# A change to a kernel

A Trainium2 kernel in raw Bass. Each change is traced through the code before it is run; then its result is given, and at the end why.

## The inputs

From the reference program:

~~~python
kernel_name = 'mk_xattn_seq_d4_seqx_r4_67b0c2'
~~~

The reference program's inputs, by name, type and shape:

~~~text
x: float32 [32, 128, 1024]
ctx_4096: float32 [32, 128, 1024]
mask_Bx1x4096_ff1: float32 [32, 1, 1024]
L0_xattn_W_in: float32 [384, 128]
L0_xattn_b_in: float32 [384]
L0_xattn_W_out: float32 [128, 128]
L0_xattn_b_out: float32 [128]
L1_xattn_W_in: float32 [384, 128]
L1_xattn_b_in: float32 [384]
L1_xattn_W_out: float32 [128, 128]
L1_xattn_b_out: float32 [128]
L2_xattn_W1: float32 [6, 6]
L2_xattn_g1: float32 [6]
L2_xattn_b1: float32 [6]
L2_xattn_W2: float32 [3, 6]
L2_xattn_g2: float32 [3]
L2_xattn_b2: float32 [3]
L2_xattn_W3: float32 [1, 3]
L2_xattn_g3: float32 [1]
L2_xattn_b3: float32 [1]
L3_xattn_W_in: float32 [384, 128]
L3_xattn_b_in: float32 [384]
L3_xattn_W_out: float32 [128, 128]
L3_xattn_b_out: float32 [128]
~~~

## The kernel

This version passes the check below. Parts that the changes do not touch are left out, as marked.

~~~python
import itertools
from contextlib import ExitStack
import numpy as np
import concourse.bass as bass
from concourse import mybir
F32 = mybir.dt.float32
BF16 = mybir.dt.bfloat16
U16 = mybir.dt.uint16
ALU = mybir.AluOpType
ACT = mybir.ActivationFunctionType
AX = mybir.AxisListType
N, C, T = 32, 128, 1024
# ... lines 13 to 20 left out
LAYERS = 3
KEY_BUFS = 3
BPB = 2
# ... lines 24 to 26 left out
PAIRS = T // (2 * CHUNK)
BSTEPS = LAYERS * PAIRS
STEPS = BPB * BSTEPS
# ... lines 30 to 36 left out
SQUARE_AT, SPLIT_AT, MASK_AT = 5, 17, 20
# ... lines 38 to 42 left out
LOW_AT, TABLE_AT, HIGH_AT, OWN_AT = 4, 5, 11, 12
LOW_OUT_AT, LOW_IN_AT = 5, 6
HOT_AT, FETCH_AT, SELECT_AT = 8, 10, 12
APART_AT, R2_AT, YX_AT, ABS_AT, RATIO_AT, ANGLE_AT, TURN_AT, SPH_AT = 34, 36, 39, 41, 42, 44, 46, 47
TAIL = SPH_AT + 1
GROUPS = 32
NF = NT * GROUPS
# ... lines 50 to 53 left out
def real(i, r, per):
    return not isinstance(i, int) or 0 <= i * per + r < BODY * per
def uses_of_step(i, s):
    uses = []
    u, w = s // BSTEPS, s // PAIRS
    if real(i, s, STEPS):
        for h in XX_AT.get(s % BSTEPS, ()):
            if real(i, u + 1, BPB):
                uses.append(("xx", u + 1, h))
        part = s % PAIRS - 2
        if part >= 0 and real(i, w + 1, PASSES):
            uses.append((PARTS[part][0], w + 1, PARTS[part][1]))
    r = s - LAG_O
    if real(i, r, STEPS) and r % 4 == 3:
# ... lines 68 to 96 left out
def at_least(i, count, before):
    return max(count, before) if isinstance(i, int) else count
def flat(ap):
    return ap.rearrange("p a b -> p (a b)")
START = 1
# ... lines 102 to 104 left out
def attention_and_neighbours(nc, dram, keep):
    with ExitStack() as es:
# ... lines 107 to 111 left out
        def sem(name):
            counts.append(es.enter_context(nc.semaphore(name)))
            return counts[-1]
# ... lines 115 to 118 left out
        neg3 = sb("neg3", [3, 1])
# ... lines 120 to 128 left out
        mask = sb("mask", [128, BPB, T])
# ... lines 130 to 133 left out
        mask_row = sb("mask_row", [3, BPB, T], BF16)
# ... lines 135 to 154 left out
        nbr_t = sb("nbr_t", [128, NF], U16)
        high_u = sb("high_u", [128, NF], U16)
        high = sb("high", [128, NF, 2], BF16)
        iota8 = sb("iota8", [128, 8], BF16)
        turns = sb("turns", [128, 2])
        oh_b = sb("oh_b", [128, NF, 8], BF16)
# ... lines 161 to 167 left out
        apart = sb("apart", [128, 3, NF])
        sqr = sb("sqr", [128, 3, NF])
        r2 = sb("r2", [128, 2, NF])
        r2m = sb("r2m", [128, 2, NF])
        root = sb("root", [128, 2, NF])
        good = sb("good", [128, 2, NF])
        degen = sb("degen", [128, 2, NF])
        yy = sb("yy", [128, 2, NF])
        xx = sb("xx", [128, 2, NF])
        big, ratio = sqr[:, 0:2, :], apart[:, 0:2, :]
        angle = sb("angle", [128, 2, NF])
        hot, ay, ax, flag, sph = low_all, r2, r2m, r2, angle
        turn, quarter, down_sign, left_sign, left_half = good, degen, yy, xx[:, 1, :], xx[:, 0, :]
# ... lines 181 to 190 left out
        mask_in = [sem(f"mask_in{u}") for u in range(BPB)]
# ... lines 192 to 199 left out
        mask_row_ready = sem("mask_row_ready")
        keys_in = [sem(f"keys_in{b}") for b in range(KEY_BUFS)]
        bias_ready = sem("bias_ready")
        scored = sem("scored")
# ... lines 204 to 225 left out
        low_step = sem("low_step")
        low_ready = sem("low_ready")
        high_pair = sem("high_pair")
        high_ready = sem("high_ready")
# ... lines 230 to 244 left out
        root_ready = sem("root_ready")
        degen_ready = sem("degen_ready")
        signs_ready = sem("signs_ready")
        yx_step = sem("yx_step")
        yx_ready = sem("yx_ready")
# ... lines 250 to 255 stand in the diff
        sph_ready = sem("sph_ready")
        sph_out = sem("sph_out")
        passed = sem("passed")
        CONSTS = [(ident, dram["ident"]), (pick3, dram["pick3"]), (ones3, dram["ones3"]),
                  (neg3, dram["neg3"]), (half_neg, dram["half_neg"]), (pow_half, dram["pow_half"]), (iota_p, dram["iota_p"]), (iota8, dram["iota8"]), (turns, dram["turns"])]
# ... lines 261 to 263 left out
        def landed(eng, arrivals, i, u):
            eng.wait_ge(arrivals[u % BPB], START + (i + u // BPB + 1) * 16)
# ... lines 266 to 275 left out
        def place(r):
            return (r // PAIRS) % LAYERS, r // BSTEPS
        def y_half(w):
            return w % 2
        def lagging(i, s, at):
            v, rest_of = divmod(s - BSTEPS - at, BSTEPS)
            return v if rest_of == 0 and real(i, v, BPB) else None
        def lagging_tile(i, s, at):
            v, rest_of = divmod(s - BSTEPS - at, BSTEPS)
            if rest_of % SPAN or not real(i, v, BPB):
                return None
            return v, rest_of // SPAN
        def alone(eng):
            eng.sem_inc(passed, 1)
        block = es.enter_context(nc.Block())
        @block.sync
        def _(sp):
            for u in range(BPB):
# ... lines 294 to 303 left out
                sp.dma_start(mask[:, u, :], dram["mask"][u].broadcast_to([128, T])).then_inc(mask_in[u], 16)
                sp.dma_start(xb[:, u, :], dram["x"][u]).then_inc(x_in[u], 16)
            def columns_out(i, ub):
                copied(sp, i, ("xx", ub, 0))
                alone(sp)
                copied(sp, i, ("xx", ub, 1))
                alone(sp)
                sp.wait_ge(table_ready, at_least(i, START + i * BPB + ub - 1, START))
                alone(sp)
                sp.dma_start(dram["half_norms"][i * BPB + ub], vrow[0:1, :]).then_inc(cols_out, 16)
                for c, row in enumerate((0, 2, 1)):
                    sp.dma_start(pts[:, ub % BPB, :].rearrange("p (t c) -> p t c", c=3)[:, :, c],
                                 dram["ctx"][i * BPB + ub][row].rearrange("(t p) -> p t", p=128), allow_slow_non_contiguous=True).then_inc(pts_in[ub % BPB], 16)
            def columns_in(i, ub):
                sp.wait_ge(cols_out, START + (i * BPB + ub + 1) * 16)
                alone(sp)
                sp.wait_ge(pd_copied, at_least(i, START + i * 2 * TILES + 2 * NT * (ub - 1), START))
                alone(sp)
                sp.dma_start(xcol[:, ub % BPB, :], dram["half_norms"][i * BPB + ub, 0].rearrange("(t p) -> p t", p=128), allow_slow_non_contiguous=True).then_inc(cols_in[ub % BPB], 16)
            def keys_of_heads(i, pair):
                w, part = pair // (PAIRS // 2), pair % (PAIRS // 2)
                copied(sp, i, ("k", w, part // 2))
                alone(sp)
                sp.wait_ge(scored, at_least(i, START + i * STEPS + 2 * (pair - KEY_BUFS + 1), START))
                alone(sp)
# ... lines 329 to 337 left out
            def more(i, v):
                return real(i, v + BPB, BPB)
            def step(i, s):
                if real(i, s, STEPS) and s % 2 == 0 and real(i, s // 2 + KEY_BUFS - 1, STEPS // 2):
                    keys_of_heads(i, s // 2 + KEY_BUFS - 1)
                ub = s // BSTEPS + 1
                if real(i, s, STEPS) and real(i, ub, BPB):
                    if s % BSTEPS == COLS_OUT_AT:
                        columns_out(i, ub)
                    if s % BSTEPS == COLS_IN_AT:
                        columns_in(i, ub)
                v = lagging(i, s, 0)
                if v is not None:
                    b = i * BPB + v
                    if more(i, v):
                        sp.wait_ge(pd_ready, START + i * 2 * TILES + 2 * NT * (v + 1))
                        alone(sp)
                        sp.dma_start(ctx[:, v % BPB, :], dram["ctx"][b + BPB]).then_inc(ctx_in[v % BPB], 16)
                    sp.wait_ge(applied[1], START + b + 1)
                    alone(sp)
                    sp.dma_start(dram["x2"][b], xb[:, v % BPB, :]).then_inc(x2_out[v % BPB], 16)
                v = lagging(i, s, 1)
                if v is not None and more(i, v):
                    landed(sp, x2_out, i, v)
                    alone(sp)
                    sp.dma_start(xb[:, v % BPB, :], dram["x"][i * BPB + v + BPB]).then_inc(x_in[v % BPB], 16)
                v = lagging(i, s, LOW_OUT_AT)
                if v is not None:
                    b = i * BPB + v
                    sp.wait_ge(topped, START + (b + 1) * NT)
                    alone(sp)
                    sp.dma_start(dram["nbr"][b], nbr[:, v % BPB, :, :].rearrange("p t k -> p (t k)")).then_inc(nbr_out, 16)
                    sp.wait_ge(low_ready, START + b + 1)
                    alone(sp)
# ... lines 372 to 374 left out
                v = lagging(i, s, 6)
                if v is not None:
                    b = i * BPB + v
                    sp.wait_ge(masked, START + b + 1)
                    alone(sp)
                    sp.dma_start(dram["y3"][b], y_b[:, y_half(LAYERS * v + 2), :]).then_inc(y3_out, 16)
                    if more(i, v):
                        sp.dma_start(mask[:, v % BPB, :], dram["mask"][b + BPB].broadcast_to([128, T])).then_inc(mask_in[v % BPB], 16)
                v = lagging(i, s, OWN_AT)
                if v is not None:
                    b = i * BPB + v
                    sp.wait_ge(apart_ready, START + b)
                    alone(sp)
# ... lines 388 to 391 left out
                v = lagging(i, s, SPH_AT)
                if v is not None:
# ... lines 394 to 396 left out
                    alone(sp)
# ... lines 398 to 402 left out
            alone(sp)
# ... lines 404 to 408 left out
        def _(pe):
# ... lines 410 to 414 left out
            def squares(i, ub, h):
                bank = claim(i, ("xx", ub, h))
                landed(pe, ctx_in, i, ub)
                pe.wait_ge(squared, START + i * BPB + ub + 1)
                pe.matmul(bank, half_neg[:, :], sq[:, h * HALF:(h + 1) * HALF], start=True, stop=True).then_inc(pj_ready, 1)
            def projection(i, name, pw, h):
                pu, pj = pw // LAYERS, pw % LAYERS
                landed(pe, ctx_in, i, pu)
# ... lines 423 to 452 left out
            def step(i, s):
                u, w, p = s // BSTEPS, s // PAIRS, s % PAIRS
                if real(i, s, STEPS):
                    bank = SC[:, s % 2, :]
                    if p == 0:
                        pe.wait_ge(mask_row_ready, START + i * BPB + u + 1)
                        copied(pe, i, ("v", w, 0))
                        copied(pe, i, ("v", w, 1))
                    pe.wait_ge(exped, at_least(i, START + i * STEPS + s - 1, START))
                    pe.wait_ge(keys_in[s // 2 % KEY_BUFS], START + (i * (STEPS // 2 // KEY_BUFS) + s // 2 // KEY_BUFS + 1) * 128)
                    toks = p * 2 * CHUNK
                    for ch in range(2):
                        here = slice(toks + ch * CHUNK, toks + (ch + 1) * CHUNK)
                        pe.matmul(bank[64 * ch:64 * ch + 64, :].rearrange("p (h k) -> p h k", h=H), ones3[:, 0:CHUNK],
                                  mask_row[:, u, here].unsqueeze(1).to_broadcast([3, H, CHUNK]), start=True, stop=False, skip_group_check=True)
# ... lines 468 to 472 left out
                    last.then_inc(scored, 1)
# ... lines 474 to 478 left out
                if real(i, s, STEPS) and s % SPAN < 2:
# ... lines 480 to 487 left out
                if real(i, r, STEPS):
# ... lines 489 to 494 left out
                if real(i, r, STEPS):
# ... lines 496 to 505 left out
                if real(i, r, STEPS) and r % 4 == 3:
                    projected(i, r)
                for e in range(2):
                    at = lagging_tile(i, s, FETCH_AT + e)
                    if at is not None:
# ... lines 511 to 518 left out
        def _(act):
            act.wait_ge(consts_in, START + 16 * NCONST)
            act.wait_ge(zeroed, START + 2)
            act.activation(k_bias[:, :], b_in[:, :, 1], ACT.Identity, scale=DH ** -0.5).then_inc(bias_ready, 1)
# ... lines 523 to 526 left out
            def square(i, ub, first):
                landed(act, ctx_in, i, ub)
                if not first:
                    act.wait_ge(pj_ready, START + use_count(i, ("xx", ub - 1, 1), 1))
                    act.wait_ge(dist_row_ready, START + i * BPB + ub)
                act.activation(sq[:, :], ctx[:, ub % BPB, :], ACT.Square).then_inc(squared, 1)
            def squares(i, ub, h):
                bank, free = produced(i, ("xx", ub, h))
                act.wait_ge(dist_row_ready, START + i * BPB + ub)
                act.wait_ge(cols_out, START + (i * BPB + ub) * 16)
                act.activation(vrow[:, h * HALF:(h + 1) * HALF], bank, ACT.Identity).then_inc(free, 1)
            def projection(i, name, pw, h):
                done = at_least(i, START + i * STEPS + PAIRS * (pw - 1), START)
                if name != "v":
                    act.wait_ge(scored, done)
                    bank, free = produced(i, (name, pw, h))
                    here = slice(h * HALF, (h + 1) * HALF)
                    if name == "q":
                        act.activation(q_t[:, pw % 2, here], bank, ACT.Identity, bias=b_in[:, pw % LAYERS, 0:1]).then_inc(free, 1)
                    else:
                        act.activation(k_t[:, pw % 2, here], bank, ACT.Identity, scale=DH ** -0.5, bias=k_bias[:, pw % LAYERS:pw % LAYERS + 1]).then_inc(free, 1)
# ... lines 548 to 550 left out
                for e in range(2):
                    src = bank[64 * e:64 * e + 64, :].rearrange("p (m d) -> p m d", d=DH)
                    dst = v_b[64 * e:64 * e + 64, pw % 2, 8 * h:8 * h + 8, :].rearrange("p m (g e d) -> p (m g) e d", g=4, e=2)[:, :, e, :]
                    last = act.activation(dst, src, ACT.Identity)
                last.then_inc(free, 1)
            def load_low(i, v, t):
                tile = (i * BPB + v) * NT + t
                act.wait_ge(low_out, START + (i * BPB + v + 1) * 64)
                act.wait_ge(fetched, at_least(i, START + 2 * (tile - 1), START))
                alone(act)
                act.dma_start(low_all[:, t % 2, :], dram["low"][i * BPB + v][t:t + 1].broadcast_to([128, GROUPS * 128])).then_inc(low_in[t % 2], 16)
            def step(i, s):
                u = s // BSTEPS
                if real(i, s, STEPS) and s % BSTEPS == SQUARE_AT and real(i, u + 1, BPB):
# ... lines 565 to 570 left out
                if real(i, s, STEPS) and s % SPAN < 2:
                    tt, h = s // SPAN, s % SPAN
                    act.wait_ge(pd_ready, START + i * 2 * TILES + 2 * tt + h + 1)
                    act.wait_ge(topped, at_least(i, START + i * TILES + tt - DIST_BUFS + 1, START))
                    if tt % NT == 0 and h == 0:
                        landed(act, cols_in, i, u)
                    act.activation(dist[:, tt % DIST_BUFS, h * HALF:(h + 1) * HALF], PD[:, :], ACT.Identity,
                                   bias=xcol[:, u, tt % NT:tt % NT + 1]).then_inc(pd_copied, 1)
                if real(i, s, STEPS):
                    act.wait_ge(maxed, START + i * STEPS + s + 1)
                    act.wait_ge(transposed, at_least(i, START + i * STEPS + s - 3, START))
                    act.wait_ge(recip_ready, at_least(i, START + i * STEPS + s - 1, START))
# ... lines 583 to 587 left out
                if real(i, r, STEPS):
                    act.wait_ge(transposed, START + i * STEPS + r + 1)
                    act.wait_ge(pv_ready, at_least(i, START + i * STEPS + r - 1, START))
                    act.activation(prob_t[:, r % 2, :], PT[:, :], ACT.Identity).then_inc(pt_ready, 1)
                r = s - LAG_PV
                if real(i, r, STEPS):
                    act.wait_ge(pv_ready, START + i * STEPS + r + 1)
                    if r % 4 == 0 and real(i, r - 8, STEPS):
                        act.wait_ge(pj_ready, START + use_count(i, ("y", (r - 8) // PAIRS, ((r - 8) % PAIRS) // 4), 1))
                    act.activation(o_t[:, (r // 4) % 2, (r % 4) * 128:(r % 4 + 1) * 128], OP[:, r % 2, :], ACT.Identity,
                                   bias=b_in[:, (r // PAIRS) % LAYERS, 2:3]).then_inc(o_ready, 1)
                r = s - LAG_LN
                if real(i, r, STEPS) and r % PAIRS == PAIRS - 1 and place(r)[0] < 2:
                    jj, uu = place(r)
                    act.wait_ge(rstd_ready, START + i * 2 * BPB + 2 * uu + jj + 1)
                    act.activation(xb[:, uu % BPB, :], y_b[:, y_half(r // PAIRS), :], ACT.Identity, scale=rstd[:, jj, 1:2], bias=rstd[:, jj, 2:3]).then_inc(applied[jj], 1)
                for e in range(2):
                    at = lagging_tile(i, s, FETCH_AT + e)
                    if at is not None:
                        tile = (i * BPB + at[0]) * NT + at[1]
                        act.wait_ge(fetched, START + 2 * tile + e + 1)
                        act.wait_ge(selected, at_least(i, START + tile - 1, START))
                        act.activation(picked[:, at[1] % 2, e * HALF_G:(e + 1) * HALF_G], G[:, 0:HALF_G], ACT.Identity).then_inc(picked_ready, 1)
                for t in range(2):
                    v = lagging(i, s, LOW_IN_AT + 2 * t)
                    if v is not None:
                        load_low(i, v, t)
                at = lagging_tile(i, s, SELECT_AT)
                if at is not None and at[1] + 2 < NT:
                    load_low(i, at[0], at[1] + 2)
                v = lagging(i, s, APART_AT + 1)
                if v is not None:
                    act.wait_ge(apart_ready, START + i * BPB + v + 1)
                    act.activation(sqr[:, :, :], apart[:, :, :], ACT.Square).then_inc(sqr_ready, 1)
                v = lagging(i, s, R2_AT + 2)
                if v is not None:
# ... lines 624 to 627 left out
                v = lagging(i, s, ABS_AT)
                if v is not None:
                    act.wait_ge(yx_ready, START + i * BPB + v + 1)
                    act.activation(ay[:, :, :], yy[:, :, :], ACT.Abs)
                    act.activation(ax[:, :, :], xx[:, :, :], ACT.Abs).then_inc(abs_ready, 1)
                v = lagging(i, s, ABS_AT + 1)
                if v is not None:
                    b = i * BPB + v
                    act.wait_ge(abs_ready, START + b + 1)
                    act.activation(down_sign[:, :, :], yy[:, :, :], ACT.Sign, scale=SIGN_SCALE, bias=turns[:, 0:1])
# ... lines 638 to 648 stand in the diff
                    act.wait_ge(sph_out, START + (i * BPB + v) * 48)
                    act.activation(angle[:, :, :], ratio[:, :, :], ACT.Arctan).then_inc(angle_ready, 1)
            square(0, 0, True)
            for name, rel, h in FIRST_USES:
                if name == "xx":
# ... lines 654 to 658 left out
        def _(pool):
# ... lines 660 to 664 left out
            def split_row(i, ub, part, prior):
                row = dist_row[:, ub % BPB, :]
                if prior is None:
# ... lines 668 to 670 left out
                alone(pool)
                if part == 0:
                    copied(pool, i, ("xx", ub, 0))
                    copied(pool, i, ("xx", ub, 1))
                    if real(i, ub - BPB, BPB):
                        pool.wait_ge(pd_ready, START + i * 2 * TILES + 2 * NT * (ub - BPB + 1))
                    alone(pool)
                    last = pool.tensor_copy(row[0:96, :], vrow[0:96, :])
                if part == 1:
                    last = pool.tensor_tensor(rest[0:96, :], vrow[0:96, :], row[0:96, :], ALU.subtract)
# ... lines 681 to 684 left out
                if part == 4:
                    last = pool.tensor_tensor(rest[64:96, :], rest[64:96, :], row[64:96, :], ALU.subtract)
                if part == SPLITS:
                    pool.tensor_copy(row[64:96, :], rest[64:96, :]).then_inc(dist_row_ready, 1)
                    pool.wait_ge(dist_row_ready, START + i * BPB + ub + 1)
# ... lines 690 to 697 stand in the diff
                    pr = prob[:, r % 4, :].rearrange("p (h k) -> p h k", h=8)
                    pool.tensor_tensor(pr, pr, row_rec[:, r % 2, :].unsqueeze(2).to_broadcast([128, 8, CHUNK]), ALU.mult).then_inc(normed, 1)
                part = s % BSTEPS - SPLIT_AT
                if real(i, s, STEPS) and 0 <= part <= SPLITS and real(i, u + 1, BPB):
                    split_row(i, u + 1, part, START + i * STEPS + r + 1)
                r = s - LAG_Y
                if real(i, r, STEPS) and r % 4 == 3 and place(r)[0] < 2:
# ... lines 705 to 708 left out
                    if jj == 0:
                        landed(pool, x_in, i, uu)
# ... lines 711 to 714 left out
                if real(i, r, STEPS) and r % PAIRS == PAIRS - 1 and place(r)[0] < 2:
# ... lines 716 to 719 left out
                    alone(pool)
                    pool.tensor_scalar(rstd[:, jj, 0:1], moments[:, jj, 1:2], 1.0, EPS, ALU.mult, ALU.add).then_inc(pool_ln, 1)
                    pool.wait_ge(pool_ln, START + norm * 2 + 1)
                    pool.tensor_tensor(rstd[:, jj, 1:2], rstd[:, jj, 0:1], pow_half[:, :], ALU.pow).then_inc(pool_ln, 1)
                    pool.wait_ge(pool_ln, START + norm * 2 + 2)
                    alone(pool)
                    pool.tensor_scalar(rstd[:, jj, 2:3], moments[:, jj, 0:1], rstd[:, jj, 1:2], -1.0, ALU.mult, ALU.mult).then_inc(rstd_ready, 1)
# ... lines 727 to 732 stand in the diff
                features(i, s)
            def make_table(i, v):
                b = i * BPB + v
                n = 0
                def then(ins):
# ... lines 738 to 741 left out
                    alone(pool)
                pool.wait_ge(fetched, at_least(i, START + (b - 1) * 2 * NT, START))
                pool.wait_ge(pts_in[v % BPB], START + (i + v // BPB + 1) * 48)
                alone(pool)
                src, dst = pts[:, v % BPB, :], table[:, v % BPB, :, :]
                then(pool.tensor_copy(dst[:, 0, :], src))
                then(pool.tensor_tensor(left[:, 0, :], src, dst[:, 0, :], ALU.subtract))
                then(pool.tensor_copy(dst[:, 1, :], left[:, 0, :]))
                then(pool.tensor_tensor(left[:, 1, :], left[:, 0, :], dst[:, 1, :], ALU.subtract))
                pool.tensor_copy(dst[:, 2, :], left[:, 1, :]).then_inc(table_ready, 1)
            def select(i, v, t):
# ... lines 753 to 760 left out
                mine = oh_b[:, t * GROUPS:(t + 1) * GROUPS, :].unsqueeze(3).to_broadcast([128, GROUPS, 8, 3])
                if t == 0:
                    pool.wait_ge(high_ready, START + i * BPB + v + 1)
                pool.wait_ge(picked_ready, START + 2 * tile + 2)
                then(pool.tensor_tensor(view, view, mine, ALU.mult))
# ... lines 766 to 768 left out
            def features(i, s):
                v = lagging(i, s, APART_AT)
                if v is not None:
# ... lines 772 to 774 left out
                    pool.tensor_tensor(apart[:, :, :], rel[:, :, :, :].rearrange("p c t g -> p c (t g)"),
                                       own[:, :, :, :].rearrange("p c t g -> p c (t g)"), ALU.subtract).then_inc(apart_ready, 1)
                v = lagging(i, s, R2_AT)
                if v is not None:
# ... lines 779 to 784 left out
                    alone(pool)
                    pool.tensor_scalar(r2m[:, :, :], r2[:, :, :], TINY, None, ALU.max)
                    pool.tensor_scalar(good[:, :, :], r2[:, :, :], TINY, None, ALU.is_ge).then_inc(good_ready, 1)
                v = lagging(i, s, YX_AT)
                if v is not None:
                    b = i * BPB + v
                    pool.wait_ge(good_ready, START + b + 1)
                    alone(pool)
                    pool.tensor_scalar(degen[:, :, :], good[:, :, :], -1.0, 1.0, ALU.mult, ALU.add).then_inc(degen_ready, 1)
                    pool.tensor_tensor(yy[:, :, :], apart[:, 1:3, :], good[:, :, :], ALU.mult)
                    pool.wait_ge(root_ready, START + b + 1)
                    pool.tensor_tensor(xx[:, 0, :], root[:, 1, :], good[:, 0, :], ALU.mult)
                v = lagging(i, s, YX_AT + 1)
                if v is not None:
                    b = i * BPB + v
                    pool.tensor_tensor(xx[:, 1, :], apart[:, 0, :], good[:, 1, :], ALU.mult).then_inc(yx_step, 1)
                    pool.wait_ge(yx_step, START + b + 1)
                    pool.wait_ge(degen_ready, START + b + 1)
                    alone(pool)
                    pool.tensor_tensor(xx[:, :, :], xx[:, :, :], degen[:, :, :], ALU.add).then_inc(yx_ready, 1)
                v = lagging(i, s, ANGLE_AT)
                if v is not None:
# ... lines 807 to 815 stand in the diff
                if v is not None:
                    b = i * BPB + v
                    pool.wait_ge(turn_step, START + b * TURN_LINKS + 1)
                    alone(pool)
                    pool.tensor_tensor(angle[:, :, :], angle[:, :, :], quarter[:, :, :], ALU.add).then_inc(turn_step, 1)
                    pool.wait_ge(turn_step, START + b * TURN_LINKS + 2)
                    pool.tensor_tensor(angle[:, 1, :], angle[:, 1, :], left_sign[:, :], ALU.mult).then_inc(turn_step, 1)
                    pool.wait_ge(turn_step, START + b * TURN_LINKS + 3)
                    pool.tensor_tensor(angle[:, 1, :], angle[:, 1, :], left_half[:, :], ALU.add).then_inc(turn_step, 1)
                v = lagging(i, s, SPH_AT)
                if v is not None:
                    b = i * BPB + v
                    pool.wait_ge(turn_step, START + b * TURN_LINKS + 4)
                    alone(pool)
# ... lines 830 to 843 stand in the diff
                def counted_before(part, at):
                    first = i * TILES + new
                    ops = [op for group in TOP_PARTS[:part] + (" ".join(TOP_PARTS[part].split()[:at]),) for op in group.split()]
                    ops = sum(op[0] in "MR" and begun or op[0] in "mr" and ended for op in ops)
                    return ops if isinstance(i, int) and first == 0 else first * LINKS - 3 + ops
                def after(what):
                    for p, group in enumerate(TOP_PARTS):
                        if what in group.split():
                            dve.wait_ge(top_step, START + counted_before(p, group.split().index(what) + 1))
                            alone(dve)
                for at, op in enumerate(TOP_PARTS[part].split()):
# ... lines 855 to 859 left out
                    if op == "M0":
                        dve.wait_ge(pd_copied, START + 2 * (i * TILES + tt) + 2)
                        alone(dve)
                    if op == "m2":
                        dve.wait_ge(top_step, START + counted_before(0, 0))
                        alone(dve)
# ... lines 866 to 873 left out
                    else:
                        if t == 0 and k == 0:
                            dve.wait_ge(nbr_out, at_least(i, START + (i * BPB + uu - 1) * 16, START))
                            alone(dve)
                        last = dve.max_index(nbr[:, uu % BPB, t, k * 8:(k + 1) * 8], best, row)
                        if op == "i3":
                            last.then_inc(topped, 1)
            def step(i, s):
                u = s // BSTEPS
                if real(i, s, STEPS):
# ... lines 884 to 891 stand in the diff
                    dve.wait_ge(normed, at_least(i, START + i * STEPS + r - 1, START))
                    dve.reciprocal(row_rec[:, r % 2, :], row_sum[:, r % 2, :]).then_inc(recip_ready, 1)
                r = s - LAG_Y
                if real(i, r, STEPS) and r % 4 == 3:
                    jj, uu = place(r)
# ... lines 897 to 907 left out
                    dve.scalar_tensor_tensor(y_b[:, y_half(r // PAIRS), half], PJ[:, use_parity(i, use), :], b_out[:, jj:jj + 1], mask[:, uu % BPB, half],
                                             ALU.add, ALU.mult).then_inc(pj_free[use_parity(i, use)], 1)
# ... lines 910 to 914 left out
                if real(i, r, STEPS) and r % PAIRS == PAIRS - 1 and place(r)[0] < 2:
# ... lines 916 to 921 left out
                    alone(dve)
                    dve.bn_aggr(moments[:, jj, :], stats[:, :, :]).then_inc(moments_ready, 1)
                r = s - LAG_TOP
                if real(i, r, STEPS) or real(i, r - SPAN, STEPS):
                    neighbours(i, r)
                v = lagging(i, s, LOW_AT)
                if v is not None:
                    indices(i, v)
                v = lagging(i, s, HIGH_AT)
                if v is not None:
                    b = i * BPB + v
                    dve.wait_ge(high_pair, START + b + 1)
                    dve.wait_ge(selected, START + b * NT)
                    wide = [128, NF, 4, 2]
                    dve.tensor_tensor(oh_b[:, :, :].rearrange("p n (m two) -> p n m two", two=2), high[:, :, :].unsqueeze(2).to_broadcast(wide),
                                      iota8[:, :].rearrange("p (m two) -> p m two", two=2).unsqueeze(1).to_broadcast(wide), ALU.is_equal).then_inc(high_ready, 1)
                at = lagging_tile(i, s, HOT_AT)
                if at is not None:
# ... lines 940 to 942 left out
                    alone(dve)
                    dve.tensor_scalar(hot[:, t % 2, :], low_all[:, t % 2, :], iota_p[:, 0:1], None, ALU.is_equal).then_inc(hot_ready, 1)
                v = lagging(i, s, RATIO_AT)
                if v is not None:
                    b = i * BPB + v
                    dve.wait_ge(abs_ready, START + b + 1)
                    dve.tensor_tensor(big[:, :, :], ax[:, :, :], ay[:, :, :], ALU.max).then_inc(big_step, 1)
                    dve.wait_ge(big_step, START + b + 1)
                    alone(dve)
# ... lines 952 to 959 stand in the diff
                def link(ins):
# ... lines 961 to 967 stand in the diff
                here = nbr[:, v % BPB, :, :].rearrange("p t k -> p (t k)")
                dve.tensor_scalar(low_u[:, :], here, 127, None, ALU.bitwise_and)
# ... lines 970 to 978 stand in the diff
LOADS = (0, 4, 12, 20, K)
PARTS_S = 4
SHARE = N * NT // PARTS_S
BN_ROW = (("W1", 36), ("W2", 18), ("W3", 3), ("g1", 6), ("g2", 3), ("g3", 1), ("b1", 6), ("b2", 3), ("b3", 1))
BN_TABLES = (N, ROWS, 3, 128)
BANKS = 7
SERIAL = ["weights"] + [f"{what}{n}" for n in (1, 2, 3) for what in ("local", "mean", "spread", "var_sum", "var", "inv", "gain")]
def batch_norms(nc, dram, keep):
    att = keep["att"]
    with ExitStack() as es:
# ... lines 989 to 992 left out
        def sem(name):
            return es.enter_context(nc.semaphore(name))
        S = sb("sph_rows", [128, 4, K, NF])
# ... lines 996 to 1134 left out
        def _(pool):
            pool.memset(minus_half[:, :], -0.5).then_inc(plink, 1)
            pool.wait_ge(plink, 1)
            for n, (rows, width) in enumerate(((ROWS, 2), (ROWS, 1), (128, 1))):
                wait(pool, f"var{n + 1}")
                pool.tensor_scalar(var_eps[0:rows, 0:width], var[0:rows, 0:width], 1.0, EPS, ALU.mult, ALU.add).then_inc(plink, 1)
# ... lines 1141 to 1143 left out
        def _(act):
            wait(act, "gain1")
            for x in range(PIECES + 3):
                if x < PIECES:
                    if x >= 3:
                        act.wait_ge(z2_ready, x - 2)
                    for half in range(2):
                        act.wait_ge(z1_ready, 2 * PIECES + 2 * x + half + 1)
                        act.activation(h1[:, x % 3, half, :], Z[0:ROWS, 2 * (x % 2) + half, :], ACT.Identity, scale=gain[0][0:ROWS, half:half + 1],
                                       bias=shift[0][0:ROWS, half:half + 1]).then_inc(u1_ready, 1)
                w = x - 3
                if w >= 0:
                    act.wait_ge(z2_seen, w + 1)
                    act.activation(piece(w), Z[0:ROWS, 4 + w % 3, :], ACT.Identity).then_inc(z2_kept, 1)
            wait(act, "gain2")
            for m in range(PAIRS_K + 2):
                if m < PAIRS_K:
                    act.activation(pair(m), pair(m), ACT.Identity, scale=gain[1][0:ROWS, 0:1], bias=shift[1][0:ROWS, 0:1]).then_inc(u2_ready, 1)
                w = m - 2
                if w >= 0:
                    act.wait_ge(z3_ready, w + 1)
                    act.activation(kept(w), Z[:, w % BANKS, :], ACT.Identity).then_inc(z3_kept, 1)
# ... lines 1166 to 1168 left out
            for x in range(PARTS_S):
                mine = att[:, x * SHARE:(x + 1) * SHARE, 0:K].rearrange("p (b t) k -> p b t k", t=NT)
                share = SHARE // NT
                act.activation(mine, by_row[:, x * share:(x + 1) * share], ACT.Identity, scale=gain[2][:, 0:1],
# ... lines 1173 to 1178 left out
        def _(dve):
            n = 0
            def link(ins):
                nonlocal n
                n += 1
                ins.then_inc(dlink, 1)
                dve.wait_ge(dlink, n)
            link(dve.memset(L3[:, :, :, :], 0.0))
            dve.wait_ge(par_in, 16 * 2)
            link(dve.tensor_reduce(w1s[:, :], w1[:, :, 3:6], AX.X, ALU.add))
            link(dve.tensor_tensor(v1[:, :, :], w1[:, :, 0:3], w1[:, :, 3:6], ALU.add))
            link(dve.scalar_tensor_tensor(v1[:, :, :], w1s[:, :].unsqueeze(2).to_broadcast([128, 6, 3]), -1.0 / 3.0, v1[:, :, :], ALU.mult, ALU.add))
            def own_block(dst, spread, src):
                wide = list(spread.shape)
                mine = chan
                for _ in range(len(wide) - 2):
                    mine = mine.unsqueeze(1)
                link(dve.tensor_tensor(spread, src, mine.to_broadcast(wide), ALU.mult))
                link(dve.tensor_reduce(dst, spread, AX.X, ALU.add))
# ... lines 1198 to 1205 left out
            dve.tensor_tensor(L1[:, :, :, :].rearrange("p h j b -> p (h j) b"), delta.unsqueeze(1).to_broadcast(wide),
                              v1c[:, :].unsqueeze(2).to_broadcast(wide), ALU.mult)
            wide = [ROWS, 3, N]
            for half in range(2):
                dve.tensor_tensor(L2[:, half, :, :], delta.unsqueeze(1).to_broadcast(wide),
                                  w2c[:, :, half].unsqueeze(2).to_broadcast(wide), ALU.mult)
            for q in range(4):
                last = dve.tensor_scalar(L3[:, q, q, :], delta, w3c[:, 0:1], None, ALU.mult)
# ... lines 1214 to 1217 left out
            def norm(which, st, rows, width, g, b):
# ... lines 1219 to 1225 left out
                link(dve.tensor_copy(mean[at], SUM[0:rows, 0:width]))
                link(dve.tensor_tensor(off[at], mv[0:rows, 0:width, 0], mean[at], ALU.subtract))
                link(dve.tensor_tensor(off[at], off[at], off[at], ALU.mult))
# ... lines 1229 to 1236 left out
            for x in range(PIECES + 3):
# ... lines 1238 to 1241 left out
                if x < PIECES:
                    dve.wait_ge(u1_ready, 2 * x + 2)
                    u1 = h1[:, x % 3, :, :].rearrange("p h c -> p (h c)")
                    dve.scalar_tensor_tensor(u1, u1, SLOPE, u1, ALU.mult, ALU.max).then_inc(h1_ready, 1)
            norm(2, st2, ROWS, 1, g2c[:, :], b2c[:, :])
            for m in range(PAIRS_K + 2):
                if m < PAIRS_K:
                    dve.wait_ge(u2_ready, m + 1)
                    dve.scalar_tensor_tensor(pair(m), pair(m), SLOPE, pair(m), ALU.mult, ALU.max).then_inc(h2_ready, 1)
# ... lines 1251 to 1258 left out
            for x in range(PARTS_S):
# ... lines 1260 to 1263 left out
                dve.tensor_tensor(att[:, own, 0:K], att[:, own, 0:K], top[:, own].unsqueeze(2).to_broadcast(wide), ALU.subtract).then_inc(lowered, 1)
# ... lines 1265 to 1272 left out
def neighbour_sum(nc, dram, keep):
    with ExitStack() as es:
# ... lines 1275 to 1279 left out
        def sem(name):
            counts.append(es.enter_context(nc.semaphore(name)))
            return counts[-1]
# ... lines 1283 to 1448 left out
        def _(act):
            def weights(b):
                act.wait_ge(at_ready, START + b(1))
                act.activation(at_n[:, :].rearrange("p (n k) -> p n k", k=KP), keep["att"][:, bass.ds(b(NT), NT), :],
                               ACT.Identity).then_inc(copied_in, 1)
            def normalise(b, u):
                act.wait_ge(rstd_ready, START + b(1, 1))
                act.activation(y[:, u, :], y[:, u, :], ACT.Identity, scale=rstd[:, 1:2], bias=rstd[:, 2:3]).then_inc(normed, 1)
            def body(i, u):
# ... lines 1458 to 1461 left out
                act.activation(x2_t[:, u, :, :].rearrange("p t c -> p (t c)"), flat(XT[:, :, :]), ACT.Identity).then_inc(xt_copied, 1)
                for x in range(2 * NT):
# ... lines 1464 to 1469 left out
                    act.activation(dst, src, ACT.Identity).then_inc(dense_copied, 1)
# ... lines 1471 to 1478 left out
        def _(pool):
            start_counts(pool, counts)
            def split_weights(b, u, read_before):
# ... lines 1482 to 1498 left out
                pool.tensor_copy(parts[:, 2], rest[:, 1, :].unsqueeze(2).to_broadcast(wide)).then_inc(at3_ready, 1)
                pool.wait_ge(at3_ready, START + b(1, 1))
            def inverse_deviation(b):
# ... lines 1502 to 1504 left out
                pool.tensor_scalar(rstd[:, 0:1], moments[:, 1:2], 1.0, EPS, ALU.mult, ALU.add).then_inc(pool_ln, 1)
# ... lines 1506 to 1510 left out
                pool.tensor_scalar(rstd[:, 2:3], moments[:, 0:1], rstd[:, 1:2], -1.0, ALU.mult, ALU.mult).then_inc(rstd_ready, 1)
# ... lines 1512 to 1527 left out
        def _(dve):
            dve.wait_ge(consts_in, START + 16 * len(CONSTS))
            def indices(b, u, j):
                n = 0
                def link(ins):
                    nonlocal n
                    n += 1
                    ins.then_inc(dstep, 1)
                    dve.wait_ge(dstep, START + b(D_STEPS, n))
# ... lines 1537 to 1549 left out
            def spread(b, i, u, t):
# ... lines 1551 to 1553 left out
                dve.tensor_tensor(oh_a[:, t % 2, :, :].rearrange("p g (a two) -> p g a two", two=2),
                                  lo2[:, u, t, :, :].unsqueeze(2).to_broadcast(wide),
                                  iota[:, :].rearrange("p (a two) -> p a two", two=2).unsqueeze(1).to_broadcast(wide), ALU.is_equal).then_inc(oh_ready, 1)
            def one_hot_blocks(b):
                wide = [128, 2 * QG, 4, 2]
                dve.tensor_tensor(oh_m[:, :, :, :].rearrange("p h c (m two) -> p (h c) m two", two=2),
                                  hi2[:, :, :, :].rearrange("p h c two -> p (h c) two").unsqueeze(2).to_broadcast(wide),
                                  iota_m[:, :].rearrange("p (m two) -> p m two", two=2).unsqueeze(1).to_broadcast(wide), ALU.is_equal).then_inc(oh_m_ready, 1)
# ... lines 1562 to 1654 left out
def kernel(**inputs):
# ... lines 1656 to 1678 left out
    dram["sph"] = [nc.dram_tensor(f"sph_scratch{c}", (N, 128, NF), F32, kind="Internal").ap() for c in range(3)]
# ... lines 1680 to 1685 left out
~~~

## The check

Each version is built for the chip and then run in the instruction-level simulator with its race detector on. The run must end, and the outputs must be finite and agree with the reference within bounds. A version can fail by a data race, a semaphore race, a deadlock, NaN or inf, wrong values, a read of memory that it has not written, or a refusal by the build. The simulator fills memory that was never written with NaN and refuses most reads of bytes that still belong to an earlier tile.

## Change 1, to the kernel above

~~~diff
--- before.py
+++ after.py
@@ -250,6 +250,10 @@
         abs_ready = sem("abs_ready")
         big_step = sem("big_step")
         least_ready = sem("least_ready")
+        excess_ready = sem("excess_ready")
+        flag_ready = sem("flag_ready")
+        high_bits_out = sem("high_bits_out")
+        turn_ready = sem("turn_ready")
         ratio_ready = sem("ratio_ready")
         angle_ready = sem("angle_ready")
         turn_step = sem("turn_step")
@@ -638,11 +642,11 @@
                     act.activation(left_sign[:, :], xx[:, 1, :], ACT.Sign, scale=SIGN_SCALE, bias=turns[:, 0:1]).then_inc(signs_ready, 1)
                     act.wait_ge(signs_ready, START + b + 1)
                     act.activation(left_half[:, :], left_sign[:, :], ACT.Identity, scale=-float(np.pi / 2), bias=turns[:, 1:2])
-                v = lagging(i, s, RATIO_AT + 2)
-                if v is not None:
-                    act.wait_ge(least_ready, START + i * BPB + v + 1)
+                v = lagging(i, s, ANGLE_AT + 1)
+                if v is not None:
+                    act.wait_ge(flag_ready, START + i * BPB + v + 1)
                     act.activation(turn[:, :, :], flag[:, :, :], ACT.Identity, scale=-2.0, bias=1.0)
-                    act.activation(quarter[:, :, :], flag[:, :, :], ACT.Identity, scale=float(np.pi / 2))
+                    act.activation(quarter[:, :, :], flag[:, :, :], ACT.Identity, scale=float(np.pi / 2)).then_inc(turn_ready, 1)
                 v = lagging(i, s, ANGLE_AT)
                 if v is not None:
                     act.wait_ge(ratio_ready, START + i * BPB + v + 1)
@@ -690,8 +694,15 @@
                     return
                 last.then_inc(pool_split, 1)
                 pool.wait_ge(pool_split, START + (i * BPB + ub) * SPLITS + part + 1)
+            def mask_rows(i, ub):
+                landed(pool, mask_in, i, ub)
+                pool.wait_ge(scored, at_least(i, START + i * STEPS + BSTEPS * (ub - 1), START))
+                alone(pool)
+                pool.tensor_scalar(mask_row[:, ub % BPB, :], mask[0:3, ub % BPB, :], 0.0, neg3[:, 0:1], ALU.is_le, ALU.mult).then_inc(mask_row_ready, 1)
             def step(i, s):
                 u = s // BSTEPS
+                if real(i, s, STEPS) and s % BSTEPS == MASK_AT - 6 and real(i, u + 1, BPB):
+                    mask_rows(i, u + 1)
                 r = s - LAG_SUM
                 if real(i, r, STEPS):
                     pool.wait_ge(recip_ready, START + i * STEPS + r + 1)
@@ -727,6 +738,12 @@
                 v = lagging(i, s, TABLE_AT)
                 if v is not None:
                     make_table(i, v)
+                v = lagging(i, s, TABLE_AT + 2)
+                if v is not None:
+                    pool.wait_ge(high_bits_out, START + i * BPB + v + 1)
+                    pool.wait_ge(high_ready, START + i * BPB + v)
+                    alone(pool)
+                    pool.tensor_copy(high[:, :, :], high_u[:, :].unsqueeze(2).to_broadcast([128, NF, 2])).then_inc(high_pair, 1)
                 at = lagging_tile(i, s, SELECT_AT)
                 if at is not None:
                     select(i, at[0], at[1])
@@ -807,9 +824,14 @@
                     b = i * BPB + v
                     pool.wait_ge(least_ready, START + b + 1)
                     pool.tensor_tensor(ratio[:, :, :], ratio[:, :, :], big[:, :, :], ALU.mult).then_inc(ratio_ready, 1)
-                v = lagging(i, s, ANGLE_AT + 1)
+                    pool.tensor_tensor(flag[:, :, :], ay[:, :, :], ax[:, :, :], ALU.subtract).then_inc(excess_ready, 1)
+                    pool.wait_ge(excess_ready, START + b + 1)
+                    alone(pool)
+                    pool.tensor_scalar(flag[:, :, :], flag[:, :, :], 0.0, None, ALU.is_gt).then_inc(flag_ready, 1)
+                v = lagging(i, s, TURN_AT)
                 if v is not None:
                     b = i * BPB + v
+                    pool.wait_ge(turn_ready, START + b + 1)
                     pool.wait_ge(angle_ready, START + b + 1)
                     pool.tensor_tensor(angle[:, :, :], angle[:, :, :], turn[:, :, :], ALU.mult).then_inc(turn_step, 1)
                 v = lagging(i, s, TURN_AT)
@@ -830,14 +852,11 @@
                     pool.tensor_tensor(sph[:, :, :], angle[:, :, :], down_sign[:, :, :], ALU.mult).then_inc(sph_ready, 1)
             for part in range(SPLITS + 1):
                 split_row(0, 0, part, None)
+            mask_rows(0, 0)
             all_steps(pool, step)
         @block.vector
         def _(dve):
             dve.wait_ge(consts_in, START + 16 * NCONST)
-            def mask_rows(i, ub):
-                landed(dve, mask_in, i, ub)
-                dve.wait_ge(scored, at_least(i, START + i * STEPS + BSTEPS * (ub - 1), START))
-                dve.tensor_scalar(mask_row[:, ub % BPB, :], mask[0:3, ub % BPB, :], 0.0, neg3[:, 0:1], ALU.is_le, ALU.mult).then_inc(mask_row_ready, 1)
             def neighbours(i, r):
                 new, part = r // SPAN, r % SPAN
                 begun, ended = real(i, r, STEPS), real(i, r - SPAN, STEPS)
@@ -884,8 +903,6 @@
                     dve.wait_ge(scored, START + i * STEPS + s + 1)
                     dve.tensor_reduce(row_max[:, s % 2, :], SC[:, s % 2, :].rearrange("p (h k) -> p h k", h=8), AX.X, ALU.max,
                                       negate=True).then_inc(maxed, 1)
-                if real(i, s, STEPS) and s % BSTEPS == MASK_AT and real(i, u + 1, BPB):
-                    mask_rows(i, u + 1)
                 r = s - LAG_SUM
                 if real(i, r, STEPS):
                     dve.wait_ge(exped, START + i * STEPS + r + 1)
@@ -952,8 +969,7 @@
                     dve.reciprocal(big[:, :, :], big[:, :, :])
                 v = lagging(i, s, RATIO_AT + 1)
                 if v is not None:
-                    dve.tensor_tensor(ratio[:, :, :], ax[:, :, :], ay[:, :, :], ALU.min)
-                    dve.tensor_tensor(flag[:, :, :], ay[:, :, :], ax[:, :, :], ALU.is_gt).then_inc(least_ready, 1)
+                    dve.tensor_tensor(ratio[:, :, :], ax[:, :, :], ay[:, :, :], ALU.min).then_inc(least_ready, 1)
             def indices(i, v):
                 b = i * BPB + v
                 n = 0
@@ -961,7 +977,7 @@
                     nonlocal n
                     n += 1
                     ins.then_inc(low_step, 1)
-                    dve.wait_ge(low_step, START + b * 2 + n)
+                    dve.wait_ge(low_step, START + b + n)
                     alone(dve)
                 dve.wait_ge(topped, START + (b + 1) * NT)
                 alone(dve)
@@ -970,9 +986,8 @@
                 link(dve.transpose(nbr_t[:, :], here))
                 dve.wait_ge(low_out, START + b * 64)
                 dve.tensor_copy(low[:, :, :].rearrange("p t k -> p (t k)"), low_u[:, :]).then_inc(low_ready, 1)
-                link(dve.tensor_scalar(high_u[:, :], nbr_t[:, :], 7, None, ALU.logical_shift_right))
-                dve.tensor_copy(high[:, :, :], high_u[:, :].unsqueeze(2).to_broadcast([128, NF, 2])).then_inc(high_pair, 1)
-            mask_rows(0, 0)
+                dve.wait_ge(high_pair, START + b)
+                dve.tensor_scalar(high_u[:, :], nbr_t[:, :], 7, None, ALU.logical_shift_right).then_inc(high_bits_out, 1)
             all_steps(dve, step)
 SLOPE = 0.2
 ROWS, PIECES = 3 * N, 2 * K
~~~

### Trace

1. Hunks in order.
 - Four semaphores are added: excess_ready, flag_ready, high_bits_out, turn_ready.
 - ScalarE: the turn/quarter block moves from RATIO_AT + 2 (44) to ANGLE_AT + 1 (45). It waits on flag_ready instead of least_ready and increments turn_ready.
 - GpSimd gains mask_rows, run at s % BSTEPS == MASK_AT - 6 (14), with buffers mask, mask_row and neg3.
 - GpSimd gains the copy high_u to high at TABLE_AT + 2 (7), which increments high_pair.
 - GpSimd at ANGLE_AT computes flag in two instructions. The multiply by turn moves from 45 to TURN_AT (46).
 - mask_rows(0, 0) moves to GpSimd's prologue, and VectorE loses mask_rows.
 - VectorE loses the flag compare, and least_ready moves to the min.
 - In indices, low_step goes from two links per batch to one, and high_u increments high_bits_out.

2. Sizes. The score matmul writes 64-row blocks per chunk, so CHUNK = 64, PAIRS = 8, BSTEPS = 24, STEPS = 48. `lagging` puts stage `at` of batch v at s = 24 + 24v + at. The next batch's stage 34 is stage 58 of this one, after SPH_AT = 47, so tails do not overlap.

3. Aliases: flag = ay = r2, ax = r2m, turn = good, quarter = degen, ratio = apart[:, 0:2], big = sqr[:, 0:2]. Does the subtract overwrite ay too soon? Its other readers are VectorE's max (42) and min (43). GpSimd runs `pool.wait_ge(least_ready, START + b + 1)`, and least_ready is now on the min, the later instruction of that queue. ScalarE's Abs writes reach GpSimd through abs_ready, on which VectorE waited before the max. The in-place write covers exactly the bytes it reads. The `least_ready` wait closes this.

4. Read-after-write inside the flag pair: `.then_inc(excess_ready, 1)`, then `pool.wait_ge(excess_ready, START + b + 1)`. For b = 0 the count goes 1 to 2 and the wait is for 2; for b = 5 the wait is for 7. The Trainium skill warns that consecutive GpSimd instructions are not a barrier between its cores; here a completion wait separates them, and each partition reads only itself. ay - ax > 0 agrees with ay > ax for finite fp32. If tiny differences were flushed, the two choices of angle would agree closely there.

5. turn and quarter overwrite good and degen. Their last readers are GpSimd instructions at 39 and 40, with yx_ready on the last of them. flag_ready comes from a later GpSimd instruction, and yx_ready also orders these reads through ScalarE's own earlier Abs wait. The ScalarE write is therefore ordered.

6. Does the multiply see turn and the add see quarter? Before, both ScalarE writes preceded Arctan, so angle_ready covered them. Now they follow Arctan (44), so angle_ready no longer covers them. The new line `pool.wait_ge(turn_ready, START + b + 1)` does: turn_ready is on quarter, the second instruction of ScalarE's strict FIFO. The quarter add follows on the same GpSimd queue. left_half and the signs are written at 42, before Arctan, so angle_ready still covers them.

7. Reuse of r2 and good for the next batch. ScalarE reads flag at 45 and GpSimd waits on turn_ready at 46, before its good write at the next R2_AT. The lines that write r2 are left out, but they lie in GpSimd's R2 block region, after that wait. ScalarE's own Abs into ay comes behind its wait on yx_ready, which GpSimd raises for the next batch only after that turn_ready wait.

8. Can 44 to 46 cycle? VectorE 43 gives least_ready; GpSimd 44 gives ratio_ready and flag_ready; ScalarE 44 runs Arctan and 45 runs turn; GpSimd 46 consumes them. Each edge goes forward in step order, or from GpSimd to ScalarE within 44, where GpSimd does not wait for Arctan until 46. No cycle.

9. low_step: the only link left is `link(dve.transpose(nbr_t...))`. Batch b ends at START + b + 1, and the wait is START + b + n with n = 1. For b = 0 that is 2, for b = 31 it is 33. The counts match. low_u is written before the transpose, whose completion is awaited before `low` is copied. nbr_t is complete before high_u is computed.

10. The high handshake. VectorE waits `high_pair, START + b`, so batch b - 1's GpSimd copy has finished reading high_u. For b = 0 the initial 1 meets it. GpSimd waits `high_bits_out, START + b + 1` before reading high_u, and `high_ready, START + b` so that the previous one-hot compare has finished reading high. VectorE at HIGH_AT = 11 keeps `high_pair, START + b + 1`. Stages run 4 (VectorE), 7 (GpSimd), 11 (VectorE). The previous high_ready is at stage -13, and select's last tile of the previous batch, 12 + 7 * 3 - 24 = 9 if SPAN is 3, still precedes 11. No cycle. The values are 0 to 7, exact in bf16.

11. mask_rows operands on GpSimd: SBUF only, three partitions from 0, a pointer scalar neg3. The existing GpSimd tensor_scalar with moments and rstd has the same pointer-scalar form. Is neg3 loaded when GpSimd reads it? The opening lines of GpSimd's block are left out, but mask_rows(0, 0) follows split_row(0, 0, 0), which runs `copied(pool, i, ("xx", ub, 0))`. ScalarE produces that after `act.wait_ge(consts_in, START + 16 * NCONST)`. That orders the load.

12. Write-after-read on mask_row: GpSimd waits scored ≥ START + 48i + 24(ub - 1). For ub = 1 that is everything before this iteration; for ub = 2 it is through step 23, the last user of slot 0. PE waits `mask_row_ready, START + i * BPB + u + 1`, and increments come one per batch in order.

13. Two waits left VectorE with the block: mask_in and scored. VectorE still reads `mask[:, uu % BPB, half]` in the projection. Is that load still ordered? GpSimd waits mask_in, increments mask_row_ready, PE waits on it before scoring, and VectorE waits on scored for maxed. That chain precedes the batch's projection. Conversely, SP reloads mask only after `masked, START + b + 1`, for a batch whose scores already needed GpSimd's mask read. Both directions are ordered.

14. Could GpSimd stall at the earlier step? For ub = 2 it waits at s = 38 for the load SP issues at s = 30. That issue waits on masked, topped and low_ready from stages near 28 to 30; the exact LAG_Y is left out. Nothing printed makes those depend on GpSimd steps at or after 38. For ub = 1 the times are 14 and 6. At the start, SP loads both masks before its steps, and GpSimd's prologue needs only prologue work from PE and ScalarE.

15. New semaphores go through `sem`, so they join counts. The left-out total leaves the semaphore limit unsummed; four more is small growth. No tile is added.

16. Weighing: no fault was found. The riskiest new access is GpSimd's read of turn and quarter, which angle_ready no longer protects; `pool.wait_ge(turn_ready, START + b + 1)` closes it. Next is VectorE's mask read, ordered through GpSimd and PE. The forecast is a pass, with residual risk in the left-out lines.

Verdict before the run: it passes the check (chance of passing: 88 in 100).

### Result

The version passed the check. It also gave the right result on a Trainium2 chip.

## Why change 1 passed

A near version failed with a data race:

~~~text
RaceCondition: Single-core race (core 0)
READ(good) without proper synchronization with prior op WRITE(good) which is Activation instruction #881, but this READ is only synchronized with Activation instructions through #877.
Prior Instruction I-13724 : ACT Activation wait:S[flag_ready]>=R[Activation_tmp_12857] out=[dt.float32@good_set:[[512, 128], [1, 512]]] in=[dt.float32@r2_set:[[512, 128], [1, 512]], 1, -2, 0] func=ActivationFunctionType.Identity 
[cut]
~~~

From that version to this one:

~~~diff
--- before.py
+++ after.py
@@ -254,4 +254,5 @@
         flag_ready = sem("flag_ready")
         high_bits_out = sem("high_bits_out")
+        turn_ready = sem("turn_ready")
         ratio_ready = sem("ratio_ready")
         angle_ready = sem("angle_ready")
@@ -646,5 +647,5 @@
                     act.wait_ge(flag_ready, START + i * BPB + v + 1)
                     act.activation(turn[:, :, :], flag[:, :, :], ACT.Identity, scale=-2.0, bias=1.0)
-                    act.activation(quarter[:, :, :], flag[:, :, :], ACT.Identity, scale=float(np.pi / 2))
+                    act.activation(quarter[:, :, :], flag[:, :, :], ACT.Identity, scale=float(np.pi / 2)).then_inc(turn_ready, 1)
                 v = lagging(i, s, ANGLE_AT)
                 if v is not None:
@@ -742,4 +743,5 @@
                     pool.wait_ge(high_bits_out, START + i * BPB + v + 1)
                     pool.wait_ge(high_ready, START + i * BPB + v)
+                    alone(pool)
                     pool.tensor_copy(high[:, :, :], high_u[:, :].unsqueeze(2).to_broadcast([128, NF, 2])).then_inc(high_pair, 1)
                 at = lagging_tile(i, s, SELECT_AT)
@@ -830,4 +832,5 @@
                 if v is not None:
                     b = i * BPB + v
+                    pool.wait_ge(turn_ready, START + b + 1)
                     pool.wait_ge(angle_ready, START + b + 1)
                     pool.tensor_tensor(angle[:, :, :], angle[:, :, :], turn[:, :, :], ALU.mult).then_inc(turn_step, 1)
~~~

The place most easily broken is GpSimd's read of `turn`, which is an alias of `good`. Before the change ScalarE wrote `turn` and `quarter` ahead of the Arctan, so a wait on angle_ready covered both. The change moves those writes to `ANGLE_AT + 1`, after the Arctan on the same queue, so angle_ready no longer says anything about them.

`pool.wait_ge(turn_ready, START + b + 1)` closes this. turn_ready is incremented by the `quarter` activation, the second of the two, and the Trainium skill gives ScalarE a strict FIFO queue, so that one count covers both writes.

The near version lacks this increment and wait. Its message names the pair's write: an Activation with scale -2 and bias 1 from r2 into good, waiting on flag_ready, which is `turn[:, :, :], flag[:, :, :]`. It is instruction #881, while the read is synchronized only through #877. The reader's instruction is cut off; it is likely the multiply of angle by turn, whose only ScalarE wait there was angle_ready. The rule, from the message: a read must be synchronized with the other engine at least through the instruction that wrote, here #881.

The near version also lacks an `alone(pool)` before the high copy; the message does not concern it.

The trace in hindsight. Step 6 decided it: it saw that angle_ready stopped covering the two writes and named the turn_ready wait. Recounted: low_step ends at START + b + 1, so 2 for b = 0 and 33 for b = 31; turn_step keeps four increments per batch; BSTEPS is 24.

Step 7 rested on left-out lines for the r2 writes, step 14 on the unprinted LAG_Y, step 15 on an unsummed semaphore total, and step 10 guessed SPAN as 3. Step 11 inferred constant loading through a chain whose middle lines are left out. The pass settles these for the simulator, and the correct chip result supports them there. No step examined the `alone(pool)` before the high copy, which also separates the near version.

To carry over. When a producer is moved behind an instruction whose semaphore used to cover it on the same queue, check that each consumer is behind a wait, its own or through a chain of waits, on a count incremented by the moved producer or by a later compute instruction or drain of that queue, or behind a barrier that drains that engine.
